# A change to a kernel

A Trainium2 kernel in raw Bass. Each change is traced through the code before it is run; then its result is given, and at the end why.

## The inputs

From the reference program:

~~~python
kernel_name = 'mk_adaln_d2_jaxref_r8_e8c1d2'
~~~

The reference program's inputs, by name, type and shape:

~~~text
L0_attn_x: float32 [8, 1024, 128]
L0_attn_W_in: float32 [128, 512]
L0_attn_conv_w: float32 [256, 1, 4]
L0_attn_conv_b: float32 [256]
L0_attn_W_x: float32 [256, 33]
L0_attn_W_dt: float32 [1, 256]
L0_attn_b_dt: float32 [256]
L0_attn_A_log: float32 [256, 16]
L0_attn_D_param: float32 [256]
L0_attn_W_out: float32 [256, 128]
L0_ffn_router_w: float32 [128, 8]
L0_ffn_w1: float32 [8, 128, 128]
L0_ffn_w2: float32 [8, 128, 128]
L0_ffn_shared_gate_up: float32 [128, 256]
L0_ffn_shared_down: float32 [128, 128]
L0_ffn_shared_gate_w: float32 [128, 1]
L0_c: float32 [8, 128]
L0_wmod: float32 [128, 768]
L1_attn_W_in: float32 [256, 128]
L1_attn_conv_w: float32 [128, 3]
L1_attn_W_x: float32 [96, 128]
L1_attn_W_dt: float32 [128, 64]
L1_attn_b_dt: float32 [128]
L1_attn_A_log: float32 [128, 16]
L1_attn_D_param: float32 [128]
L1_attn_W_C: float32 [128, 16]
L1_attn_W_out: float32 [128, 128]
L1_ffn_gate_w: float32 [8, 128]
L1_ffn_gate_b: float32 [8]
L1_ffn_expert_w: float32 [8, 128, 128]
L1_ffn_expert_b: float32 [8, 128]
L1_c: float32 [8, 128]
L1_wmod: float32 [128, 768]
~~~

## The kernel

This version passes the check below. Parts that the changes do not touch are left out, as marked.

~~~python
from contextlib import ExitStack
import concourse.bass as bass
from concourse import mybir
F32 = mybir.dt.float32
ALU = mybir.AluOpType
ACT = mybir.ActivationFunctionType
AX = mybir.AxisListType
P = 128
NB = 8
T = 1024
D = 128
DI = 256
NS = 16
# ... lines 14 to 20 left out
SHI = 4
SLO = NS // SHI
R = P // SLO
KPH = P // R
# ... lines 25 to 30 left out
S0 = KPH * H0 * NC * SHI
S1 = KPH * NC * SHI
KS0 = S0 // SHI
# ... lines 34 to 37 left out
def adaln_blocks(nc, x_in, w, rows0_dram, rows1_dram, comb0_dram, comb1_dram, gates_dram, out):
    with ExitStack() as ctx:
# ... lines 40 to 103 left out
        xs = sb("xs", [P, H0, T])
        zs = sb("zs", [P, H0, T])
        xs1 = sb("xs1", [P, T])
        zs1 = sb("zs1", [P, T])
        conv0_bc = zs[:, 0, :].rearrange("p (k d) -> p k d", k=TAPS0)
        conv1_bc = zs[:, 1, 0:TAPS1 * D].rearrange("p (k d) -> p k d", k=TAPS1)
        xdbl = sb("xdbl", [1 + 2 * NS, T])
# ... lines 111 to 113 left out
        dtx1 = sb("dtx1", [P, T])
# ... lines 115 to 152 left out
        mm = ps("mm", [P, MB, CH])
# ... lines 154 to 167 left out
        s_in_act = sem("s_in_act")
# ... lines 169 to 172 left out
        s_dtpre = sem("s_dtpre")
        s_pre = sem("s_pre")
# ... lines 175 to 188 left out
        s_carry = sem("s_carry")
        s_hc = sem("s_hc")
        s_hsum = sem("s_hsum")
        s_y1 = sem("s_y1")
        s_y2 = sem("s_y2")
        s_wg = sem("s_wg")
        s_out0 = sem("s_out0")
        s_xr0 = sem("s_xr0")
        s_cy = sem("s_cy")
        s_out1 = sem("s_out1")
        s_o1 = sem("s_o1")
        s_o1T = sem("s_o1T")
        s_xr2 = sem("s_xr2")
        s_lg = sem("s_lg")
        s_route = sem("s_route")
        s_ex = sem("s_ex")
        s_sg = sem("s_sg")
        s_combT = sem("s_combT")
        s_combT_act = sem("s_combT_act")
        s_crow = [sem(f"s_crow{i}") for i in range(3)]
        s_h1 = sem("s_h1")
        s_h1a = sem("s_h1a")
        s_sh = sem("s_sh")
        s_hw = sem("s_hw")
        s_hws = sem("s_hws")
        s_hwu = sem("s_hwu")
        s_hw1 = sem("s_hw1")
        s_ffn = sem("s_ffn")
        s_xr1 = sem("s_xr1")
        s_xo = sem("s_xo")
        s_store = [sem(f"s_store{c}") for c in range(NC)]
        N_CONST = 9 + NE + 1 + KPH + SLO + TAPS0 + TAPS1
        N_COPIED = 6
        N_MODS = N_COPIED + 4 + 4
        N_SETUP = N_MODS + 3 * 2 + 3 * 4
        IN0, SCAN0, ROUTE0, MOE0, IN1, SCAN1, TAIL1, MOE1 = \
            "in0", "scan0", "route0", "moe0", "in1", "scan1", "tail1", "moe1"
        LAG = {IN0: 0, SCAN0: 1, ROUTE0: 1, MOE0: 2, IN1: 2, SCAN1: 2, TAIL1: 3, MOE1: 3}
        STEPS = S0 + S1
        N_MOE1, N_IN0, N_IN1, N_MOE0 = range(4)
        NORM_MODS = {N_MOE0: (0, 3, ROUTE0), N_MOE1: (1, 3, MOE1), N_IN1: (1, 0, IN1), N_IN0: (0, 0, IN0)}
        IN_1 = {("xs", c): 2 * H0 + c for c in range(NC)} | {("zs", c): 2 * H0 + NC + c for c in range(NC)}
        IN_0 = {(what, c, m): c * (2 * H0 + 2 * NC) + H0 * k + m
                for c in range(NC) for k, what in enumerate(("xs", "zs")) for m in range(H0)}
        XDBL_1 = {c: 1 + c for c in range(NC)}
        XDBL_0 = {0: 0, 1: 1 + NC}
        DTPRE_1 = {c: H0 + c for c in range(NC)}
        DTPRE_0 = {(c, m): c * (H0 + NC) + m for c in range(NC) for m in range(H0)}
        N_ROUTE = (21, 19)
        ROUTE_FIRST = (N_ROUTE[1], 0)
        ROUTE_ORDER = (1, 0)
        EXP0 = NE + 1
        END1 = {NC - 1: 0} | {c: c + 1 for c in range(NC - 1)}
        Y0 = 1
        PLAN = []
        def plan(stage, engine, step, piece, *args):
            PLAN.append((step, stage, engine, piece, args))
        def plan_norm(stage, pos, steps, apart=0):
            plan(stage, "dve", steps[0], "stats", pos)
            plan(stage, "pool", steps[1], "rstd", pos)
            for c in range(NC):
                plan(stage, "act", steps[2], "norm", pos, c)
                plan(stage, "pe", steps[3] + apart * c, "xnT", pos, c)
                plan(stage, "act", steps[4] + apart * c, "hT", pos, c)
        def plan_router(stage, f, steps, apart=0):
            plan(stage, "pe", steps[0], "lg", f)
            plan(stage, "dve", steps[1], "route_max", f)
            plan(stage, "act", steps[2], "ex", f)
            plan(stage, "dve", steps[3], "route_first", f)
            plan(stage, "dve", steps[4], "route_second", f)
            for c in range(NC):
                plan(stage, "pe", steps[5] + apart * c, "combT", f, c)
                plan(stage, "act", steps[6] + apart * c, "combT", f, c)
                plan(stage, "sp", steps[6] + apart * c, "comb_store", f, c)
        def plan_end1(stage, c, steps):
            plan(stage, "dve", steps[0], "y_sum1", c)
            plan(stage, "pe", steps[1], "out1", c)
            plan(stage, "dve", steps[2], "gate1", c)
            plan(stage, "pe", steps[3], "out1_T", c)
            plan(stage, "dve", steps[4], "residual1", c)
# ... lines 269 to 275 stand in the diff
        plan(MOE1, "sp", 0, "gate_load", 2)
        plan(SCAN0, "pool", 4, "w_gate")
        def pair_step(k):
            return 4 * k + 2 * (k >= 3)
        for c in range(NC):
            for p in range((NE + 2) // 2):
                s = pair_step(c * (NE + 2) // 2 + p)
                for e in (2 * p, 2 * p + 1):
                    plan(MOE0, "pe", s, "h1", c, e)
                    if e < EXP0:
                        plan(MOE0, "act", s + 1, "silu_h", c, e)
                    if e < NE:
                        plan(MOE0, "dve", s + 3, "hw0", c, e)
                        plan(MOE0, "pe", s + 4, "second0", c, e)
                    if e < EXP0:
                        n = c * EXP0 + e - 3
                        cc, ee = n // EXP0, n % EXP0
                        r = 0 if n < 0 else pair_step(cc * (NE + 2) // 2 + ee // 2) + 3 + (ee == NE)
                        plan(MOE0, "sp", r, "comb_rep", c * EXP0 + e)
            plan(MOE0, "dve", s + 3, "shared", c)
            plan(MOE0, "pool", s + 4, "hws", c)
            plan(MOE0, "pe", s + 5, "second0", c, NE)
            plan(MOE0, "dve", s + 7, "scale", 0, c)
            plan(MOE0, "pool", s + 8, "moe_sum", 0, c)
            plan(SCAN0, "sp", s + 8, "load_again", c)
        plan_norm(MOE1, N_MOE1, (5, 7, 9, 12, 13))
        plan_router(MOE1, 1, (20, 21, 24, 26, 28, 40, 40), 1)
# ... lines 303 to 309 stand in the diff
        for c in range(NC):
            plan(IN1, "pe", 58, "xdbl1", c)
# ... lines 312 to 332 stand in the diff
                plan(IN0, "act", at_step["xs_act"], "silu0", "xs", c, m)
            for m in range(H0):
                plan(IN0, "pe", at_step["zs"], "in0", "zs", c, m)
                plan(IN0, "act", at_step["zs_act"], "silu0", "zs", c, m)
            plan(IN0, "pe", at_step["xdbl"], "xdbl0", c)
            plan(IN0, "act", at_step["xdbl"] + 1, "xdbl0", c)
            plan(IN0, "sp", at_step["xdbl"] + 1, "rows0", c)
            for m in range(H0):
                plan(IN0, "pe", at_step["dtpre"][m], "dtpre0", c, m)
                plan(IN0, "act", at_step["dtpre"][m] + 1, "relu_abs0", c, m)
            plan(IN0, "act", at_step["soft"], "soft0", c)
# ... lines 344 to 350 stand in the diff
            plan(MOE1, "pe", s + 1, "bias1", c)
            for e in range(NE):
                r = s + 1 + (5 * e) // 4
                plan(MOE1, "pool", r, "hw1", c, e)
                plan(MOE1, "pe", r + 1, "second1", c, e)
                plan(MOE1, "sp", r - 4 if c or e > 2 else s - 2, "comb_rep", NC * EXP0 + c * NE + e)
# ... lines 357 to 368 stand in the diff
        beside = {}
        for step, stage, engine, piece, args in sorted(PLAN, key=lambda p: p[0]):
            n = step + AHEAD[engine]
            n = min(max(n, -1), S0 - 1 if stage == IN1 else STEPS - 1)
            beside.setdefault((engine, n), []).append((stage, piece, args))
        def pieces(engine, n):
            return beside.get((engine, n), [])
        SIGNALS = {
            ("dve", "stats"): lambda pos: [(s_stats, 2)],
            ("dve", "route_max"): lambda f: [(s_route, 3)],
            ("dve", "route_first"): lambda f: [(s_route, 3 + 5)],
            ("dve", "route_second"): lambda f: [(s_route, N_ROUTE[f] - 11)],
            ("dve", "hw0"): lambda c, e: [(s_hw, 1)],
            ("dve", "shared"): lambda c: [(s_sh, 1)],
            ("dve", "scale"): lambda f, c: [(s_ffn, 1)],
            ("dve", "step0"): lambda c, m: [(s_dt, 1)],
            ("dve", "step1"): lambda c: [(s_dt, 1)],
            ("dve", "y_sum0"): lambda i: [(s_y1, 1)],
            ("dve", "y_sum1"): lambda c: [(s_cy, 1), (s_y1, 1)],
            ("dve", "residual0"): lambda c: [(s_xr0, 1)],
            ("dve", "gate1"): lambda c: [(s_o1, 1)],
            ("dve", "residual1"): lambda c: [(s_xr2, 1)],
            ("dve", SCAN0): lambda: [(s_u, S0), (s_scan, S0), (s_carry, S0 // SHI // NC)],
            ("dve", SCAN1): lambda: [(s_u, S1), (s_scan, S1), (s_carry, S1 // SHI // NC)],
            ("pool", "rstd"): lambda pos: [(s_rstd, 4)],
            ("pool", "w_gate"): lambda: [(s_wg, 1)],
            ("pool", "dtx0"): lambda c, m: [(s_dtx, 1)],
            ("pool", "dtx1"): lambda c: [(s_dtx, 1)],
            ("pool", "y_gated"): lambda i: [(s_y2, 1)],
            ("pool", "hw1"): lambda c, e: [(s_hw1, 1)],
            ("pool", "hws"): lambda c: [(s_hws, 1)],
            ("pool", "moe_sum"): lambda f, c: [(s_xo if f else s_xr1, 1)],
            ("pool", SCAN0): lambda: [(s_hc, S0)],
            ("pool", SCAN1): lambda: [],
            ("act", "norm"): lambda pos, c: [(s_xn, 1)],
            ("act", "hT"): lambda pos, c: [(s_hT, 1)],
            ("act", "silu0"): lambda what, c, m: [(s_in_act, 1)],
            ("act", "silu1"): lambda what, c: [(s_in_act, 1)],
            ("act", "xdbl0"): lambda c: [(s_xdbl_act, 1)],
            ("act", "xdbl1"): lambda c: [(s_xdbl_act, 1)],
            ("act", "cmat"): lambda c: [(s_cmat, 1)],
            ("act", "relu_abs0"): lambda c, m: [(s_pre, 2)],
            ("act", "relu_abs1"): lambda c: [(s_pre, 2)],
            ("act", "soft0"): lambda c: [(s_soft, 2)],
            ("act", "soft1"): lambda: [(s_soft, 2)],
            ("act", "ex"): lambda f: [(s_ex, 1)] + ([(s_sg, 1)] if f == 0 else []),
            ("act", "combT"): lambda f, c: [(s_combT_act, 1)],
            ("act", "silu_h"): lambda c, e: [(s_h1a, 1)],
            ("act", SCAN0): lambda: [(s_da, S0)],
            ("act", SCAN1): lambda: [(s_da, S1)],
            ("pe", "xnT"): lambda pos, c: [(s_xnT, 1)],
            ("pe", "in0"): lambda what, c, m: [(s_in, 1)],
            ("pe", "in1"): lambda what, c: [(s_in, 1)],
            ("pe", "xdbl0"): lambda c: [(s_xdbl, 1)],
            ("pe", "xdbl1"): lambda c: [(s_xdbl, 1)],
            ("pe", "cmat"): lambda c: [(s_cpe, 1)],
            ("pe", "dtpre0"): lambda c, m: [(s_dtpre, 1)],
            ("pe", "dtpre1"): lambda c: [(s_dtpre, 1)],
            ("pe", "lg"): lambda f: [(s_lg, 1)],
            ("pe", "combT"): lambda f, c: [(s_combT, 1)],
            ("pe", "h1"): lambda c, e: [(s_h1, 1)],
            ("pe", "second0"): lambda c, e: [(s_hwu, 1)],
            ("pe", "second1"): lambda c, e: [(s_hwu, 1)],
            ("pe", "bias1"): lambda c: [],
            ("pe", "out0"): lambda c: [(s_out0, 1)],
            ("pe", "out1"): lambda c: [(s_out1, 1)],
            ("pe", "out1_T"): lambda c: [(s_o1T, 1)],
            ("pe", SCAN0): lambda: [(s_dtxrep, S0 // SHI), (s_hsum, S0)],
            ("pe", SCAN1): lambda: [(s_dtxrep, S1 // SHI), (s_hsum, S1)],
            ("sp", "load_x"): lambda: [(s_x, 16)],
            ("sp", "load_again"): lambda c: [(s_again[c], 16)],
            ("sp", "rows0"): lambda c: [(s_rows0[c], 16)],
            ("sp", "rows1"): lambda: [(s_rows1, 16)],
            ("sp", "fill_b"): lambda lay, c: [(s_brep[lay][c], 16 * SLO)],
            ("sp", "fill_c"): lambda: [(s_crep, 16 * SLO)],
            ("sp", "comb_store"): lambda f, c: [(s_comb_row[f][c], 16)],
            ("sp", "comb_rep"): lambda n: [(s_crow[n % 3], 16)],
            ("sp", "gate_load"): lambda g: [(s_gate[g], 16)],
            ("sp", "store"): lambda c: [(s_store[c], 16)],
            ("sp", SCAN0): lambda: [(s_dtrep[i], S0 // SHI // 2 * SLO * 16) for i in range(2)],
            ("sp", SCAN1): lambda: [(s_dtrep[i], S1 // SHI // 2 * SLO * 16) for i in range(2)],
        }
        given = [SIGNALS[engine, piece](*args) for _, _, engine, piece, args in PLAN]
        given += [SIGNALS[engine, stage]() for engine in AHEAD for stage in (SCAN0, SCAN1)]
# ... lines 453 to 474 left out
        def bank_use(piece, args):
# ... lines 476 to 480 left out
            if piece in ("xdbl1", "xdbl0"):
                idx = (XDBL_1 if piece == "xdbl1" else XDBL_0)[args[0]]
                return ("xdbl", idx), s_xdbl_act, idx + 1
            if piece == "cmat":
                return ("cmat", args[0]), s_cmat, args[0] + 1
            if piece in ("dtpre1", "dtpre0"):
                idx = DTPRE_1[args[0]] if piece == "dtpre1" else DTPRE_0[args]
                return ("dtpre", idx), s_pre, 2 * (idx + 1)
# ... lines 489 to 517 left out
        bank = {}
        holder = [None] * MB
        order = [-1] * MB
        before = {}
        for n, (name, _, _) in enumerate(uses):
# ... lines 523 to 550 left out
        def _(sp_):
# ... lines 552 to 587 left out
            def fill_b(t, lay, c):
                cols = slice(CH * c, CH * c + CH)
                if lay:
                    wait_all((s_rows1, at(s_rows1, t, 16)), (s_u, at(s_u, t, S0 // NC * (c + 1))))
                    rep_rows(b_rep[:, c, :, :], rows1_dram, 0, s_brep[1][c], cols)
                elif c == 0:
                    wait_all((s_rows0[0], at(s_rows0[0], t, 16)), (s_u, at(s_u, t, S0 + S1 // NC)))
# ... lines 595 to 598 left out
            def fill_c(t):
                wait_all((s_rows0[0], at(s_rows0[0], t, 16)), (s_rows0[1], at(s_rows0[1], t, 16)),
                         (s_hc, at(s_hc, t, S0)))
                rep_rows(c_rep, rows0_dram, 1 + NS, s_crep, slice(0, T))
            def rows0(t, c):
# ... lines 604 to 606 left out
                sp_.dma_start(rows0_dram[:, cols], xdbl[:, cols]).then_inc(s_rows0[c], 16)
            def rows1(t):
                wait_all((s_xdbl_act, at(s_xdbl_act, t, XDBL_1[NC - 1] + 1)), (s_brep[1][0], at(s_brep[1][0], t, 0)),
                         (s_brep[1][1], at(s_brep[1][1], t, 0)))
                sp_.dma_start(rows1_dram, xdbl[0:NS, :]).then_inc(s_rows1, 16)
# ... lines 612 to 644 left out
            do = {"gate_load": gate_load, "fill_b": fill_b, "fill_c": fill_c, "rows0": rows0, "rows1": rows1, "comb_store": comb_store,
                  "comb_rep": comb_rep_row, "load_again": load_again, "load_x": load_x, "store": store}
            def one_pass(t, have):
                so_far = {}
                for n in range(-1, STEPS):
                    stage = SCAN0 if n < S0 else SCAN1
                    if n in (0, S0):
                        if stage not in have:
                            stand_in(sp_, t, so_far, "sp", stage, ())
                        add_up(so_far, "sp", stage, ())
                    if n >= 0 and n % SHI == 0 and stage in have:
                        rep_dt(t, n // SHI)
                    for of, piece, args in pieces("sp", n):
                        if of in have:
                            do[piece](t, *args)
                        else:
                            stand_in(sp_, t, so_far, "sp", piece, args)
                        add_up(so_far, "sp", piece, args)
# ... lines 663 to 666 left out
        def _(pool):
# ... lines 668 to 716 left out
            def dtx_0(t, c, m):
# ... lines 718 to 720 left out
                pool.wait_ge(s_in_act, at(s_in_act, t, IN_0["xs", c, m] + 1))
                pool.tensor_tensor(dtx[:, m, v], dt[:, m, v], xs[:, m, v], ALU.mult).then_inc(s_dtx, 1)
            def dtx_1(t, c):
                v = slice(CH * c, CH * c + CH)
                pool.wait_ge(s_dt, at(s_dt, t, c + 1))
                pool.wait_ge(s_in_act, at(s_in_act, t, IN_1["xs", c] + 1))
                pool.tensor_tensor(dtx1[:, v], dt1[:, v], xs1[:, v], ALU.mult).then_inc(s_dtx, 1)
            def y_gated(t, i):
# ... lines 729 to 732 left out
                pool.tensor_tensor(y2[:, m, :], y1[:], zs[:, m, CH * c:CH * c + CH], ALU.mult).then_inc(s_y2, 1)
# ... lines 734 to 753 left out
            do = {"w_gate": w_gate, "rstd": rstd_, "dtx0": dtx_0, "dtx1": dtx_1, "y_gated": y_gated, "hws": hws, "hw1": hw1,
                  "moe_sum": moe_sum}
            def one_pass(t, have):
# ... lines 757 to 761 left out
                for n in range(-1, STEPS):
                    if 0 <= n < S0 and SCAN0 in have:
# ... lines 764 to 777 left out
        def _(act):
# ... lines 779 to 784 left out
            def norm(t, pos, c):
                src = {N_MOE0: xr0, N_MOE1: xr2, N_IN1: xr1, N_IN0: xa}[pos]
# ... lines 787 to 792 left out
            def hT_(t, pos, c):
                lay, j, stage = NORM_MODS[pos]
                seq = seq_slice(t - LAG[stage])
                used, n = {N_MOE0: (s_in, IN_1["zs", NC - 1] + 1), N_MOE1: (s_hw1, 0), N_IN1: (s_h1, NC * (NE + 2)),
# ... lines 797 to 803 left out
                dst = {N_IN0: hTa, N_MOE1: hTb, N_IN1: hTc, N_MOE0: hTc}[pos]
                act.activation(dst[:, 3 + CH * c:3 + CH * c + CH], bank_of(("norm", pos, c)), ACT.Identity,
                               bias=mods[:, lay, j, seq], scale=mods[:, lay, j + 1, seq]).then_inc(s_hT, 1)
            def silu0(t, what, c, m):
# ... lines 808 to 810 left out
                if what == "xs":
# ... lines 812 to 814 left out
                dst = (xs if what == "xs" else zs)[:, m, CH * c:CH * c + CH]
                act.activation(dst, bank_of(("in", idx)), ACT.Silu, bias=conv_b0[:, m:m + 1] if what == "xs" else 0.0
                               ).then_inc(s_in_act, 1)
            def silu1(t, what, c):
                idx = IN_1[what, c]
                act.wait_ge(s_in, at(s_in, t, idx + 1))
                if what == "xs":
# ... lines 822 to 825 left out
                dst = (xs1 if what == "xs" else zs1)[:, CH * c:CH * c + CH]
                act.activation(dst, bank_of(("in", idx)), ACT.Silu).then_inc(s_in_act, 1)
            def xdbl_0(t, c):
                act.wait_ge(s_xdbl, at(s_xdbl, t, XDBL_0[c] + 1))
                act.wait_ge(s_rows1, at(s_rows1, t, 16 if c else 0))
                act.copy(xdbl[:, CH * c:CH * c + CH], bank_of(("xdbl", XDBL_0[c]))[0:1 + 2 * NS, :]).then_inc(s_xdbl_act, 1)
            def xdbl_1(t, c):
# ... lines 833 to 835 left out
                act.copy(xdbl[0:NS, CH * c:CH * c + CH], bank_of(("xdbl", XDBL_1[c]))[0:NS, :]).then_inc(s_xdbl_act, 1)
            def cmat(t, c):
                act.wait_ge(s_cpe, at(s_cpe, t, c + 1))
                act.wait_ge(s_cy, at(s_cy, t, 1))
                act.copy(c_mat[:, CH * c:CH * c + CH], bank_of(("cmat", c))).then_inc(s_cmat, 1)
            def relu_abs(t, i, relu_to, abs_to, bias):
                act.wait_ge(s_dtpre, at(s_dtpre, t, i + 1))
                v = bank_of(("dtpre", i))
# ... lines 844 to 851 left out
            def relu_abs1(t, c):
# ... lines 853 to 856 left out
                relu_abs(t, DTPRE_1[c], dtx1[:, v], dt1[:, v], b_dt1[:, 0:1])
            def soft(t, v, last, before):
# ... lines 859 to 862 left out
            def soft0(t, c):
                soft(t, dt[:, :, CH * c:CH * c + CH], DTPRE_0[c, H0 - 1], 2 + 2 * c)
            def soft1(t):
                soft(t, dt1[:], DTPRE_1[NC - 1], 0)
# ... lines 867 to 885 left out
            do = {"norm": norm, "hT": hT_, "silu0": silu0, "silu1": silu1, "xdbl0": xdbl_0, "xdbl1": xdbl_1,
                  "cmat": cmat, "relu_abs0": relu_abs0, "relu_abs1": relu_abs1, "soft0": soft0, "soft1": soft1, "ex": ex_,
                  "combT": combT_, "silu_h": silu_h}
            def one_pass(t, have):
                so_far = {}
                for n in range(-1, STEPS):
                    stage, neg_a = (SCAN0, neg_a0) if n < S0 else (SCAN1, neg_a1)
                    if n in (0, S0):
# ... lines 894 to 896 left out
                    if n >= 0 and stage in have:
                        kn = KPH if n >= S0 else H0 * KPH
                        j, i = n // SHI, n % SHI
                        k = (j - (KS0 if n >= S0 else 0)) % kn
# ... lines 901 to 913 left out
        def _(dve):
# ... lines 915 to 952 left out
            def stats_(t, pos):
                src = {N_MOE0: xr0, N_MOE1: xr2, N_IN1: xr1, N_IN0: xa}[pos]
                s_src, n_src = {N_MOE0: (s_xr0, NC), N_MOE1: (s_xr2, 1), N_IN1: (s_xr1, NC), N_IN0: (s_x, 16)}[pos]
# ... lines 956 to 972 left out
            def step1(t, c):
                v = slice(CH * c, CH * c + CH)
                dve.wait_ge(s_soft, at(s_soft, t, 2))
                dve.scalar_tensor_tensor(out=dt1[:, v], in0=dt1[:, v], scalar=EPS, in1=dtx1[:, v], op0=ALU.add,
# ... lines 977 to 996 left out
            def y_sum0(t, i):
# ... lines 998 to 1001 left out
                dve.scalar_tensor_tensor(out=y1[:], in0=xs[:, m, CH * c:CH * c + CH], scalar=d0[:, m:m + 1],
# ... lines 1003 to 1010 left out
            def y_sum1(t, c):
                tail, k = c == NC - 1, END1[c]
                dve.wait_ge(s_hsum, at(s_hsum, t, 0 if tail else S0 + HALF * (c + 1)))
# ... lines 1014 to 1020 left out
            def gate1(t, c):
# ... lines 1022 to 1025 left out
                dve.scalar_tensor_tensor(out=y2[:, 0, :], in0=bank_of(("out1", c)),
                                         scalar=mods[:, 1, 2, seq_slice(t - LAG[TAIL1 if tail else SCAN1])],
# ... lines 1028 to 1099 left out
            do = {"stats": stats_, "step0": step0, "step1": step1, "hw0": hw0, "shared": shared_,
# ... lines 1101 to 1103 left out
            def product(t, n):
                j, i = n // SHI, n % SHI
                c = (n - S0) // HALF if n >= S0 else n // (H0 * HALF)
                if i == 0:
                    dve.wait_ge(s_dtxrep, at(s_dtxrep, t, j + 1))
                    if n in (0, S0 // NC):
                        dve.wait_ge(s_brep[0][c], at(s_brep[0][c], t, 16 * SLO * c))
                    elif n in (S0, S0 + HALF):
# ... lines 1112 to 1114 left out
            def scan(t, n):
                lay1 = n >= S0
                c = (n - S0) // HALF if lay1 else n // (H0 * HALF)
# ... lines 1118 to 1121 left out
                dve.wait_ge(s_hc, at(s_hc, t, min(max(n - HR + 1, 0), S0)))
                dve.wait_ge(s_hsum, at(s_hsum, t, n - HR + 1 if lay1 else 0))
                first = 0 if n < S0 else S0
                if c == 0:
                    ends = (S0 // NC // SHI if lay1 else 0) + (n - first) // SHI
                else:
                    ends = S0 // NC // SHI + (HALF // SHI if lay1 else 0)
# ... lines 1129 to 1135 left out
            def one_pass(t, have):
# ... lines 1137 to 1139 left out
                for n in range(-1, STEPS):
                    stage = SCAN0 if n < S0 else SCAN1
                    if n in (0, S0):
# ... lines 1143 to 1147 left out
                    if n >= 0 and stage in have:
                        if n + 1 not in (S0, STEPS):
# ... lines 1150 to 1159 left out
        def _(pe):
# ... lines 1161 to 1169 left out
            for g, (lay, j) in enumerate(((0, 2), (0, 5), (1, 5))):
# ... lines 1171 to 1190 left out
            def in0(t, what, c, m):
                pe.wait_ge(s_hT, at(s_hT, t, NC * N_IN0 + NC))
                v = claim(pe, t, ("in", IN_0[what, c, m]))
                if what == "xs":
# ... lines 1195 to 1199 left out
            def in1(t, what, c):
                pe.wait_ge(s_hT, at(s_hT, t, NC * N_IN1 + NC))
                v = claim(pe, t, ("in", IN_1[what, c]))
                if what == "xs":
# ... lines 1204 to 1207 left out
            def xdbl_0(t, c):
                pe.wait_ge(s_in_act, at(s_in_act, t, IN_0["xs", c, H0 - 1] + 1))
                v = claim(pe, t, ("xdbl", XDBL_0[c]))
                for m in range(H0):
                    ins = pe.matmul(v[0:1 + 2 * NS, :], w_x0[:, m, :], xs[:, m, CH * c:CH * c + CH],
                                    start=(m == 0), stop=(m == H0 - 1))
                ins.then_inc(s_xdbl, 1)
            def xdbl_1(t, c):
                pe.wait_ge(s_in_act, at(s_in_act, t, IN_1["xs", c] + 1))
                v = claim(pe, t, ("xdbl", XDBL_1[c]))
                pe.matmul(v[0:NS, :], w_x1b[:], xs1[:, CH * c:CH * c + CH], start=True, stop=True).then_inc(s_xdbl, 1)
            def cmat(t, c):
                v = claim(pe, t, ("cmat", c))
                pe.matmul(v, w_cx1[:], xs1[:, CH * c:CH * c + CH], start=True, stop=True).then_inc(s_cpe, 1)
            def dtpre0(t, c, m):
                pe.wait_ge(s_xdbl_act, at(s_xdbl_act, t, XDBL_0[c] + 1))
                v = claim(pe, t, ("dtpre", DTPRE_0[c, m]))
                pe.matmul(v, w_dt0[0:1, P * m:P * m + P], xdbl[0:1, CH * c:CH * c + CH],
                          start=True, stop=True).then_inc(s_dtpre, 1)
            def dtpre1(t, c):
                pe.wait_ge(s_in_act, at(s_in_act, t, IN_1["xs", c] + 1))
                v = claim(pe, t, ("dtpre", DTPRE_1[c]))
                pe.matmul(v, w_dtx1[:], xs1[:, CH * c:CH * c + CH], start=True, stop=True).then_inc(s_dtpre, 1)
            def lg_(t, f):
                hT, wr, width = (hTb, gate_w1, NE) if f else (hTc, router, NE + 1)
                pe.wait_ge(s_hT, at(s_hT, t, NC * (N_MOE1 if f else N_MOE0) + NC))
# ... lines 1234 to 1290 left out
            do = {"xnT": xnT, "in0": in0, "in1": in1, "xdbl0": xdbl_0, "xdbl1": xdbl_1, "cmat": cmat, "dtpre0": dtpre0,
                  "dtpre1": dtpre1, "lg": lg_, "combT": combT_, "h1": h1_, "second0": second0, "bias1": bias1,
                  "second1": second1, "out0": out0, "out1": out1, "out1_T": out1_T}
            def replicate(t, j):
# ... lines 1295 to 1300 left out
                src = dtx1 if lay1 else dtx[:, m, :]
                pe.matmul(dtx_rep[:, j % 2, :], rep[:, k % KPH, :], src[:, CH * c:CH * c + CH],
                          start=True, stop=True).then_inc(s_dtxrep, 1)
            def state_sums(t, n):
                j, i = n // SHI, n % SHI
                kk, half = j % KPH, j // KPH
                if n < S0:
# ... lines 1308 to 1316 left out
            def one_pass(t, have):
# ... lines 1318 to 1321 left out
                for n in range(-1, STEPS):
                    stage = SCAN0 if n < S0 else SCAN1
                    if n in (0, S0):
# ... lines 1325 to 1406 left out
~~~

## The check

Each version is built for the chip and then run in the instruction-level simulator with its race detector on. The run must end, and the outputs must be finite and agree with the reference within bounds. A version can fail by a data race, a semaphore race, a deadlock, NaN or inf, wrong values, a read of memory that it has not written, or a refusal by the build. The simulator fills memory that was never written with NaN and refuses most reads of bytes that still belong to an earlier tile.

## Change 1, to the kernel above

~~~diff
--- before.py
+++ after.py
@@ -269,7 +269,7 @@
         plan_end1(TAIL1, NC - 1, (-1, 0, 1, 2, 3))
         for c in range(NC - 1):
             o = S0 + HALF * (c + 1)
-            plan_end1(SCAN1, c, (o + 2, o + 5, o + 7, o + 8, o + 10))
+            plan_end1(SCAN1, c, (o + 2, o + 5, o + 7, o + 9, o + 11))
         plan(SCAN0, "sp", 0, "gate_load", 0)
         plan(SCAN0, "sp", 0, "fill_b", 0, 1)
         plan(MOE0, "sp", 0, "gate_load", 1)
@@ -303,7 +303,7 @@
         plan_norm(IN1, N_IN1, (47, 48, 49, 50, 51), 1)
         for c in range(NC):
             plan(IN1, "pe", 53 + c, "in1", "xs", c)
-            plan(IN1, "act", 54 + c, "silu1", "xs", c)
+            plan(IN1, "act", 55, "silu1", "xs", c)
         for c in range(NC):
             plan(IN1, "pe", 56, "dtpre1", c)
             plan(IN1, "act", 57, "relu_abs1", c)
@@ -312,21 +312,21 @@
             plan(IN1, "act", 58, "xdbl1", c)
         plan(IN1, "act", 58, "soft1")
         for c in range(NC):
-            plan(IN1, "dve", 60, "step1", c)
-            plan(IN1, "pool", 61, "dtx1", c)
+            plan(IN1, "dve", 61, "step1", c)
+            plan(IN1, "pool", 62, "dtx1", c)
         for c in range(NC):
-            plan(IN1, "pe", 59, "in1", "zs", c)
-            plan(IN1, "act", 60, "silu1", "zs", c)
+            plan(SCAN1, "pe", 66, "in1", "zs", c)
+            plan(SCAN1, "act", 66, "silu1", "zs", c)
         for c in range(NC):
-            plan(IN1, "pe", 61, "cmat", c)
-            plan(IN1, "act", 61, "cmat", c)
+            plan(SCAN1, "pe", 68, "cmat", c)
+            plan(SCAN1, "act", 68, "cmat", c)
         plan(IN1, "sp", 55, "rows1")
         plan(IN1, "sp", 55, "fill_b", 1, 0)
         plan(SCAN1, "sp", S0, "fill_b", 1, 1)
         plan(IN0, "sp", 2, "load_x")
         plan_norm(IN0, N_IN0, (30, 31, 33, 42, 43))
-        IN0_STEPS = ({"xs": 45, "xs_act": 48, "zs": 49, "zs_act": 50, "xdbl": 51, "dtpre": (53, 55), "soft": 66},
-                     {"xs": 67, "xs_act": 72, "zs": 73, "zs_act": 74, "xdbl": 76, "dtpre": (78, 78), "soft": 79})
+        IN0_STEPS = ({"xs": 45, "xs_act": 48, "zs": 49, "zs_act": 50, "xdbl": 49, "dtpre": (51, 52), "soft": 71},
+                     {"xs": 70, "xs_act": 74, "zs": 75, "zs_act": 76, "xdbl": 79, "dtpre": (81, 81), "soft": 82})
         for c, at_step in enumerate(IN0_STEPS):
             for m in range(H0):
                 plan(IN0, "pe", at_step["xs"] + m, "in0", "xs", c, m)
@@ -344,7 +344,7 @@
             for m in range(H0):
                 plan(IN0, "dve", at_step["soft"] + 3 + m, "step0", c, m)
                 plan(IN0, "pool", at_step["soft"] + 4 + m, "dtx0", c, m)
-        plan(IN0, "sp", S0 + 14, "fill_c")
+        plan(IN0, "sp", S0 + 17, "fill_c")
         plan(IN0, "sp", S0 + HALF + 4, "fill_b", 0, 0)
         for c in range(NC):
             s = S0 + 12 * c
@@ -357,12 +357,12 @@
             plan(MOE1, "dve", s + 12, "scale", 1, c)
             plan(MOE1, "pool", s + 13, "moe_sum", 1, c)
             plan(MOE1, "sp", s + 13, "store", c)
-        plan_norm(ROUTE0, N_MOE0, (77, 78, 79, 82, 83))
-        plan_router(ROUTE0, 0, (84, 86, 87, 88, 89, 91, 92))
+        plan_norm(ROUTE0, N_MOE0, (79, 80, 81, 83, 84))
+        plan_router(ROUTE0, 0, (86, 87, 88, 89, 90, 92, 92))
         for i in range(NC * H0):
             plan(SCAN0, "dve", HALF * (i + 1) + 3, "y_sum0", i)
             plan(SCAN0, "pool", HALF * (i + 1) + 4, "y_gated", i)
-        for c, o in enumerate((44, 75)):
+        for c, o in enumerate((44, 77)):
             plan(SCAN0, "pe", o, "out0", c)
             plan(SCAN0, "dve", o + 1, "residual0", c)
         AHEAD = {"dve": 0, "act": DR - 1, "pool": -1, "pe": -2, "sp": 2 * SHI}
~~~

### Trace

1. Hunks in order.
 - `plan_end1(SCAN1, c, ...)`: `out1_T` moves from o+8 to o+9, `residual1` from o+10 to o+11. Touches a `mm` bank, `s_o1T`, `s_xr2`.
 - `silu1 xs`: 54 + c becomes 55. Touches `xs1`, `s_in_act`.
 - `step1` 60 to 61, `dtx1` 61 to 62. Touches `dt1`, `dtx1`, `s_dt`, `s_dtx`.
 - `in1 zs` and its `silu1` go to stage SCAN1, step 66. `cmat` on both engines goes to SCAN1, step 68. Touches `hTc`, `zs1`, `c_mat`, banks, `s_in`, `s_in_act`, `s_cpe`, `s_cmat`.
 - `IN0_STEPS`: half 0 has xdbl and dtpre earlier and soft later. Half 1 moves later throughout.
 - `fill_c`: S0+14 to S0+17.
 - `plan_norm(ROUTE0...)` and its router move later. `out0` for half 1 goes from 75 to 77, its `residual0` to 78.

2. Constants. SLO = 4, R = 32 and KPH = 4. The tables and waits fit NC = 2 and H0 = 2, so S0 = 64, S1 = 32, STEPS = 96 and HALF = 16. A piece lands at loop index step + AHEAD: dve +0, pool −1, pe −2, sp +8, act +DR−1, with IN1 capped at 63 and the others at 95. The value of DR is left out.

3. Do the counts of `s_in` and `s_in_act` still match `IN_0` and `IN_1`? Indices: IN_0 half 0 is 0..3, IN_1 xs 4,5, IN_1 zs 6,7, IN_0 half 1 is 8..11. PE order is xs 45,46, zs 49,49, in1 xs 53,54, in1 zs 66,66, xs 70,71, zs 75,75. That is 0..11. ACT order is 48, 50, 55, 66, 74, 76, the same sequence. `sorted(PLAN, key=lambda p: p[0])` is stable, so c stays in order inside a step. The new 66 precedes 70 and 74, which closes it.

4. `XDBL_0` = {0: 0, 1: 3}, `XDBL_1` = {0: 1, 1: 2}. PE runs xdbl at 49, 58, 58, 79; ACT at 50, 58, 58, 80. Both match. `DTPRE_0` is 0,1 then 4,5 and `DTPRE_1` is 2,3. PE: 51, 52, 56, 56, 81, 81. ACT: 52, 53, 57, 57, 82, 82. Both match. `soft1` with before 0 runs at 58, `soft0` with before 2 at 71 and before 4 at 82. At step 82 both `relu_abs0` pieces are planned before `soft0`, so the stable sort keeps them first.

5. Can the earlier xdbl0 at 49 read `xs` too soon? It has `pe.wait_ge(s_in_act, at(s_in_act, t, IN_0["xs", c, H0 - 1] + 1))`, a value of 2, produced by ACT at 48. `dtpre0` at 51 waits `XDBL_0[c] + 1`, produced at 50. Half 1 waits for 10 at 79, produced at 74, and dtpre at 81 waits for 4, produced at 80. Both reads are guarded.

6. `xdbl` is shared with layer 1. `xdbl_1` overwrites rows 0..15 at 58. PE's reads of row 0 for half 0 (51, 52) are seen complete by ACT through `act.wait_ge(s_dtpre, at(s_dtpre, t, i + 1))` at 52 and 53. The DMA read by `rows0` goes out at step 50, and the guard before `xdbl_1` is in left-out lines. `rows0` still precedes `rows1` on sp. For half 1, `act.wait_ge(s_rows1, at(s_rows1, t, 16 if c else 0))` demands all 16, and `rows1` issues at sp index 63. That holds.

7. Stage change of zs and cmat. LAG[IN1] and LAG[SCAN1] are both 2, so the pieces belong to the same sequence, and `SIGNALS` is keyed by piece, not stage. PE indices are 64 and 66, inside the SCAN1 range. Could an IN1 piece run while the SCAN1 half is absent? With equal lags both stages should be in `have` together, so the stand-ins do not split.

8. Is `hTc` overwritten before the late zs matmul at 66? The `hT_` of N_MOE0 is at 84 and its table entry is `(s_in, IN_1["zs", NC - 1] + 1)`, which is 8, reached at PE step 66. The writer is held for that count. The matmul's own read waits `NC * N_IN1 + NC` = 6 on `s_hT`, reached at 52.

9. `cmat` on PE has no wait for `xs1` of its own. PE has already waited `IN_1["xs", c] + 1` in `dtpre1` at 56 for both halves, and `xs1` is next written in the following pass. ACT's copy waits `s_cy` at 1, the tail `y_sum1` at step −1, which frees the old half 1 of `c_mat`. The old half 0 was read at 82 of the previous pass, before that tail in DVE order. The next reader whose counter points at it, `y_sum1(0)`, is at 82, fourteen steps after 68. Its wait on `s_cmat` is in left-out lines 1014-1020; no printed line orders it wrongly. The old readers of `zs1` are covered by `s_o1` at 1 when ACT writes at 66.

10. `step1` at 61 and `dtx1` at pool index 61 stay under the cap of 63. `step1` waits `s_soft` 2, given at 58; `dtx_1` waits `s_dt` c + 1 and `s_in_act` 5 or 6. Does sp stall in a cycle? sp reaches `rep_dt` 16 at index 64, nominal time 56, and must get `dt1` from step 61. Before that, at index 63, stand `rows1` and `fill_b(1,0)`, which need ACT step 58 and `s_u` 32. MOE0's last comb row is earlier, and MOE1's first `comb_rep` is step 62, index 70. Nothing sp issues after index 64 is needed by DVE up to 61. No cycle.

11. Half 1 of IN0 against SCAN0's tail. `silu0 xs` at 74 follows `y_sum0(3)` at 67, and zs at 76 follows `y_gated(3)` at 68. Half 0's relu_abs writes `dt` and `dtx` at 52 and 53, while SCAN0 uses half 0 only for n < 32. `soft0` at 71 feeds step0 at 74, 75; half 1 gives 85, 86, with dtx0 at 86, 87. The capped end at 95 is not exceeded.

12. `fill_c` at 81 is sp index 89; `rows0(1)` at 80 is index 88, ahead of it. `fill_c` waits both `s_rows0` and `s_hc` at S0. `fill_b(0,0)` at 84 is index 92 and `rep_dt` 23 is issued before it in that index. `comb_store` remains at 92.

13. Route chain: out0 77, residual0 78, stats 79, rstd 80, norm 81, xnT 83, hT 84, lg 86, route_max 87, ex 88, first 89, second 90, combT 92. Each producer precedes its consumer. `s_stats` order 5, 30, 47, 79 fits N_MOE1, N_IN0, N_IN1, N_MOE0. `y2`: PE reads it for out0 at 77, and `gate1(0)` writes it at 87. `residual1(0)` at 91 comes after MOE1's half 0 sum at 77.

14. Banks. Do the shifted PE uses make a cycle? At 49 three claims stand together (zs, zs, xdbl), all released by ACT at 50. At 66 and 68 pairs are released at once; 70, 71 are released at 74, before 75. At 85, 86 out1 and lg overlap one MOE1 accumulator, released at 87 and 88, and out1_T follows at 89. MB, HR and the assignment loop are left out. Each claim waits for a release only a few steps ahead, and no printed release depends on a later PE piece.

15. Weighing: every fixed index table keeps its order and no fault appears. The riskiest new access is the PE read of `hTc` by `in1 zs` at 66, closed by N_MOE0's `(s_in, IN_1["zs", NC - 1] + 1)`. The remaining risk is a left-out wait in `y_sum1` or a bank cycle. The forecast is a pass.

Verdict before the run: it passes the check (chance of passing: 84 in 100).

### Result

The version passed the check.

## Why change 1 passed

A near version failed with a data race:

~~~text
PsumBankConflict: PSUM bank conflict (core 0): Activation READ(mm) and the earlier PE WRITE(mm) both use PSUM bank 6, partitions 0-31, and nothing orders them: the earlier instruction is PE instruction #60 and engine Activation is only synchronized with PE instructions through #59.
Prior Instruction I-12440 :  PE Matmult wait:S[s_in_act]>=7 out=[dt.float32@mm_set+512:[[1536, 128], [1, 512]]] in=[dt.float32@xdbl_set:[[1024, 1], [1, 512]], dt.float32@w_dt0_set+128:[[256, 1], [1, 128]]] start_tensor_calc=True stop_tensor_calc=True tile_size=(32, 128) tile_position=(0, 0)  update:S[s_dtpre]++1
[cut]
~~~

From that version to this one:

~~~diff
--- before.py
+++ after.py
@@ -326,5 +326,5 @@
         plan(IN0, "sp", 2, "load_x")
         plan_norm(IN0, N_IN0, (30, 31, 33, 42, 43))
-        IN0_STEPS = ({"xs": 45, "xs_act": 48, "zs": 49, "zs_act": 50, "xdbl": 51, "dtpre": (53, 56), "soft": 71},
+        IN0_STEPS = ({"xs": 45, "xs_act": 48, "zs": 49, "zs_act": 50, "xdbl": 49, "dtpre": (51, 52), "soft": 71},
                      {"xs": 70, "xs_act": 74, "zs": 75, "zs_act": 76, "xdbl": 79, "dtpre": (81, 81), "soft": 82})
         for c, at_step in enumerate(IN0_STEPS):
~~~

The easiest place to break is the order in which PE raises `s_dtpre`. `relu_abs` waits only for a count, `act.wait_ge(s_dtpre, at(s_dtpre, t, i + 1))`, so increments must come in the order of `DTPRE_0` (0, 1, then 4, 5) and `DTPRE_1` (2, 3).

Here `"dtpre": (51, 52)` puts both half 0 pieces ahead of the two `dtpre1` at 56, so count 2 really means piece (0, 1) is done.

The near version had `(53, 56)`. Its `dtpre0(0, 1)` shared step 56 with both `dtpre1`, which are planned earlier; the stable `sorted(PLAN, key=lambda p: p[0])` put it last. The increments then came as indices 0, 2, 3, 1, and piece (0, 1) raised the count to 4 while its reader waits for 2. In a pass with IN1, ACT is covered: both `relu_abs1` stand ahead of `relu_abs0(0, 1)` in step 57, and the second waits for 4. The exposed pass is one that has IN0 but not IN1, where the first stand-in for `dtpre1` supplies the 2 (the body of `stand_in` is left out, so this is inferred from `SIGNALS` and `one_pass`).

The message names the writer: `xdbl_set` with `w_dt0_set+128` is `dtpre0`, half 0, m = 1, PE #60, while Activation was synchronized only through #59. The reader is cut off; it is likely `relu_abs0(0, 1)`. The rule, that each count must stand for its own producer, comes from the code; the unordered bank access comes from the message.

The trace in hindsight. The forecast was right. Step 4 decided it: it recounted the PE order 51, 52, 56, 56, 81, 81 against `DTPRE_0` and `DTPRE_1`, exactly the match that the near version loses. Step 15 named the `hTc` read as the riskiest access; the near run shows the `s_dtpre` order to be fragile, which step 4 had already closed.

Steps 6 and 9 rested on left-out guards (before `xdbl_1`, and in `y_sum1`), step 7 on an assumption about `have`, and step 14 on the left-out bank assignment. The pass settles the doubts of step 15, a left-out `y_sum1` wait and a bank cycle, for the simulator only; the chip is not run.

To carry over. When a schedule change moves pieces that share one counting semaphore, list the increments in their real issue order, ties within a step included, and compare them with the fixed index table that the waits use.
